# A change to a kernel

A Trainium2 kernel in raw Bass. Each change is traced through the code before it is run; then its result is given, and at the end why.

## The inputs

From the reference program:

~~~python
kernel_name = 'mk_adaln_ffn_d4_seqx_r8_746b77'
~~~

The reference program's inputs, by name, type and shape:

~~~text
x: float32 [64, 32, 512]
itok_B_8_3872: int32 [64]
itok_B_1_14: int32 [64]
itok_B_0_7: int32 [64]
itok_B_9_3973: int32 [64]
L0_cond_log_dt: float32 [32]
L0_cond_C: float32 [32, 64, 2]
L0_cond_log_A_real: float32 [32, 64]
L0_cond_A_imag: float32 [32, 64]
L0_cond_D: float32 [32]
L0_ffn_weight_fp8: float8_e4m3fn [512, 512]
L0_ffn_weight_scale: float32 [1]
L1_cond_weight: float32 [16, 512, 512]
L1_ffn_w1: float32 [1376, 512]
L1_ffn_w2: float32 [1376, 512]
L1_ffn_w3: float32 [512, 1376]
L2_cond_W: float32 [512, 512]
L2_cond_Wr: float32 [8, 512]
L2_cond_A: float32 [8, 16, 512]
L2_cond_B: float32 [8, 512, 16]
L2_ffn_Wq: float32 [64, 512]
L2_ffn_Wr: float32 [48, 64]
L2_ffn_aux_keys: float32 [128, 64]
L2_ffn_aux_values: float32 [128, 512]
L2_ffn_Wvd: float32 [32, 512]
L2_ffn_Wvu: float32 [512, 32]
L2_ffn_Wu1: float32 [128, 512]
L2_ffn_bu1: float32 [128]
L2_ffn_Wu2: float32 [1, 128]
L2_ffn_bu2: float32 [1]
L2_ffn_gate_w1: float32 []
L2_ffn_gate_bias: float32 []
L2_ffn_log_rel: float32 [128]
L3_cond_conv_w: float32 [1, 1, 5]
L3_ffn_W: float32 [512, 512]
L3_ffn_b: float32 [512]
L3_ffn_A: float32 [512, 32]
L3_ffn_Bmat: float32 [32, 512]
L3_ffn_LiMEs: float32 [8, 32]
~~~

## The kernel

This version passes the check below. Parts that the changes do not touch are left out, as marked.

~~~python
import numpy as np
import concourse.bass as bass
from concourse import mybir
from contextlib import ExitStack
f32 = mybir.dt.float32
f16 = mybir.dt.float16
bf16 = mybir.dt.bfloat16
i32 = mybir.dt.int32
u8 = mybir.dt.uint8
u16 = mybir.dt.uint16
ALU = mybir.AluOpType
ACT = mybir.ActivationFunctionType
AX = mybir.AxisListType
P = 128
NB, S, D = 64, 32, 512
TOK = NB * S
DC = D // P
TB = 4
# ... lines 19 to 21 left out
MODES = 64
LA, LC = 16, 32
# ... lines 24 to 41 left out
CMULT = LC + LA
# ... lines 43 to 49 left out
STEEP = 2.0 ** 40
ROUND = float(1.5 * 2 ** 23)
LOG2E = float(np.log2(np.e))
LN2_HI = float(np.float32(0.693359375))
LN2_LO = float(np.log(2.0) - 0.693359375)
TWO_PI = 2 * np.pi
# ... lines 56 to 58 left out
C_ID = 0
C_MUL = C_ID + P
# ... lines 61 to 63 left out
C_BND = C_PCOL + 1
C_COLS = C_BND + len(BOUNDS)
# ... lines 66 to 76 left out
def build(nc, A, out):
    ctx = ExitStack()
    with ctx:
# ... lines 80 to 84 left out
        X = sb("X", [P, DC, TOK])
# ... lines 86 to 102 left out
        both = [wf[:, wl0 + o * 2 * HL:wl0 + (o + 1) * 2 * HL] for wf, o in ((w1f, 0), (w1f, 1), (w1f, 2), (w2f, 0))]
        rest = w2f[:, wl0 + 2 * HL:wl0 + 2 * HL + DC * 2 * HR].rearrange("p (k m h) -> p k m h", k=DC, m=2)
        cst = sb("cst", [P, C_COLS])
# ... lines 106 to 113 left out
        NTR = LC + 2 * LA
        trig = w1f[:, 0:S * NTR].rearrange("p (h m) -> p h m", h=S)
        dec = w1f[:, S * NTR:S * (NTR + CMULT)].rearrange("p (h m) -> p h m", h=S)
# ... lines 117 to 125 left out
        sm = w2f[:, n0:n0 + 32 * S].rearrange("p (k h) -> p k h", h=S)
# ... lines 127 to 272 left out
        hi64 = slice(YM, P)
        diag = w2f[hi64, 2048:4096]
        sl, lg3, pr3, mk3, tp3, tm3 = (w2f[:, 4096 + 128 * i:4096 + 128 * i + k * 8].rearrange("p (t k) -> p t k", t=8)
                                       for i, k in enumerate([16, 8, 8, 8, 8, 8]))
# ... lines 277 to 290 left out
        lv = sb("lv", [P, TT])
        lvs = sb("lvs", [P, 2])
        lrn = sb("lrn", [P, TT])
# ... lines 294 to 300 stand in the diff
                p_prep a_v1 p_v2 p_lg d_gl a_ge d_gate p_ha a_ha p_gx d_hg p_c2 a_c2 g_xc
                p_tr d_st p_q a_q p_gup a_gu p_lr a_lr p_sc d_am a_pr a_lv p_lv a_sg d_un a_gt
                d_pn p_pt a_pt p_aux d_x3 p_za a_zt d_yd d_ys a_yg d_gex p_gb a_g d_zg p_sl d_mx g_mx d_lg3 a_e3 d_th a_mk
# ... lines 304 to 326 left out
        def normed(eng, u):
            if u == 0:
                eng.wait_ge(s["g_nrm"], 1)
            else:
                eng.wait_ge(s["d_nrm"], u)
# ... lines 332 to 352 left out
        def quant_dests(u):
            kind, c = UNITS[u]
            out_, n = [], QB[u]
            if kind == 1:
                h = HCH[c]
                for m, wf in enumerate((w1f, w2f)):
# ... lines 359 to 368 left out
            rows = slice(g * 2 * P + q, (g + 1) * 2 * P, 2)
            for m, c0 in enumerate(range(0, NH, 4)):
# ... lines 371 to 379 left out
        def done_step(p, kind, o):
            return NPROD * p + PRODUCTS.index((kind, o)) + 1
        def out_done(name, p, o):
            return 2 * OH * p + OH * ["M1", "C10"].index(name) + o + 1
        def tok(tb):
            return slice(tb * TW, (tb + 1) * TW)
        def tile(tb, t):
            return slice(tb * TW + t * P, tb * TW + (t + 1) * P)
        @block.sync
        def _(sp):
# ... lines 390 to 401 stand in the diff
            sp.dma_start(wsc[:, :], A["w0scale"].partition_broadcast(P)).then_inc(s["l_w0"], 16)
            sp.wait_ge(s["g_dsk"], 1)
            for q in range(4):
                sp.dma_start(sm[q * 32:q * 32 + 1, 5, 0:HQ], A["Dskip"][q * HQ:(q + 1) * HQ].rearrange("(a h) -> a h", a=1)
                             ).then_inc(s["l_dsk"], 16)
            for c in range(DC):
                sp.dma_start(uc[:, c, :], A["xconv"][c]).then_inc(s["l_u"], 16)
            def load_unit(u):
                kind, c = UNITS[u]
                if u >= 2:
                    sp.wait_ge(s["m_ready"], 15 * (u - 1))
# ... lines 413 to 419 left out
                else:
                    g, q = c // 2, c % 2
                    o = q * (2 * HID - HALF)
                    for k in range(2):
                        cols = slice(k * HALF // 2, (k + 1) * HALF // 2)
# ... lines 425 to 431 stand in the diff
            kr = kv[:, PAD:KROW].rearrange("h (a c) -> a h c", a=LA)
            sp.wait_ge(s["d_k"], 1)
            for q in range(4):
                sp.dma_start(kr[:, q * HQ:(q + 1) * HQ, :], ksb[q * 32:q * 32 + LA, :, :]).then_inc(s[f"l_kp{q}"], 16)
            sp.wait_ge(s["l_kpz"], 16)
            for g in range(HG):
# ... lines 438 to 441 left out
                    sp.wait_ge(s[f"l_kp{g * GH // HQ}"], 16)
                sp.dma_start(strips[g % NS], bass.AP(kpad, g * GH * KROW + 1, [[1, P], [KROW, GH], [1, D]])
                             ).then_inc(s[f"l_strip{g % NS}"], 16)
# ... lines 445 to 450 stand in the diff
                sp.wait_ge(s["d_x1"], (tb + 1) * DC)
                sp.dma_start(xkeep.ap()[:, :, tok(tb)], X[:, :, tok(tb)]).then_inc(s["l_keep"], 16)
            def load_adapter(a):
                w = a % NWS
                if w == 2:
                    sp.dma_start(w3f[:, 2 * DC * D:2 * DC * D + (DC - 1) * D].rearrange("p (c o) -> p c o", c=DC - 1),
                                 A["wa"][a][0:(DC - 1) * P, :].rearrange("(c p) o -> p c o", p=P)).then_inc(s["l_wa2"], 16)
                    sp.dma_start(wb, A["wa"][a][(DC - 1) * P:, :]).then_inc(s["l_wa2"], 16)
# ... lines 459 to 489 left out
            sp.wait_ge(s["m_ready"], 15 * NU)
            for dst, name in ((l2a, "l2a"), (l2u, "wu1"), (l2q, "wq"), (wvd, "wvd")):
                sp.dma_start(dst, A[name].rearrange("(c p) o -> p c o", p=P)).then_inc(s["l_late"], 16)
            sp.dma_start(l2b, A["l2b"]).then_inc(s["l_late"], 16)
            sp.wait_ge(s["p_qt"], QB[NU])
            sp.wait_ge(s["p_gu"], TB * NH)
            sp.dma_start(l2w, A["l2w"].rearrange("(c p) o -> p c o", p=P)).then_inc(s["l_late"], 16)
            sp.dma_start(avT, A["avT"].rearrange("(c p) o -> p c o", p=P)).then_inc(s["l_prep"], 16)
            sp.dma_start(wvu, A["wvu"]).then_inc(s["l_prep"], 16)
            sp.dma_start(aT, A["l3aT"]).then_inc(s["l_prep"], 16)
            sp.wait_ge(s["p_down"], done_step(1, "1", OH - 1))
            sp.wait_ge(s["d_mix"], MIX["T1", 1])
            sp.wait_ge(s["l_keep"], 16 * TB)
            for tb in range(TB):
                sp.dma_start(X[:, :, tok(tb)], xkeep.ap()[:, :, tok(tb)]).then_inc(s["l_back"], 16)
            sp.wait_ge(s["p_down"], done_step(1, "5", OH - 1))
            sp.dma_start(wz[:, :, ZA:YM], A["l3a"].rearrange("(c p) o -> p c o", p=P)).then_inc(s["l_l3"], 16)
# ... lines 507 to 510 left out
            sp.dma_start(l3w, A["l3w"].rearrange("(c p) o -> p c o", p=P)).then_inc(s["l_l3w"], 16)
            sp.wait_ge(s["a_zt"], TB)
            sp.wait_ge(s["d_ys"], 1)
            for oc in range(DC):
                sp.dma_start(zq[oc * RANK:(oc + 1) * RANK, :], zt[ZA:YM, :]).then_inc(s["l_zq"], 16)
            for n in range(TB * DC):
                tb, oc = n // DC, n % DC
                sp.wait_ge(s["d_o"], n + 1)
                sp.dma_start(out[oc * P:(oc + 1) * P, tok(tb)], results[n]).then_inc(s["l_out"], 16)
            sp.wait_ge(s["l_out"], 16 * TB * DC)
        @block.gpsimd
        def _(pool):
            nc.gpsimd.memset(sm[:, 5, :], 0.0).then_inc(s["g_dsk"], 1)
# ... lines 524 to 529 stand in the diff
                             (kk[BOT:BOT + 1, 0:NSLOT], A["log_rel"].partition_broadcast(1)),
                             (bu1[:, :], A["bu1"].rearrange("(n a) -> n a", a=1)), (wu2[:, :], A["wu2"]),
                             (gsc[:, 0:1], A["gate_w1"].partition_broadcast(P)),
                             (gsc[:, 1:2], A["gate_bias"].partition_broadcast(P)),
                             (gsc[:, 2:3], A["bu2"].partition_broadcast(P)),
                             (b3[:, :], A["b3"]), (b8[:, :], A["b3row"][0:E].partition_broadcast(P)),
                             (lim[:, :], A["lim"]), (limT[:, :], A["limT"]),
                             (cw[hi64, :], A["conv_w"].partition_broadcast(NB)),
                             (lc_i[hi64, :], A["len3"].rearrange("(n a) -> n a", a=1))):
                pool.dma_start(dst, src).then_inc(s["l_sml"], 16)
# ... lines 540 to 545 stand in the diff
            h, w = unit_shape(0)
            pool.wait_ge(s["d_rmx"], 1)
            r = raw[0:h, 0, 0:w].rearrange("p (n k) -> p n k", k=BLK)
            nc.gpsimd.tensor_tensor(r, r, rmax[0:h, 0:w // BLK].unsqueeze(2).to_broadcast([h, w // BLK, BLK]),
                                    ALU.mult).then_inc(s["g_nrm"], 1)
# ... lines 551 to 554 left out
            pool.sem_inc(s["g_xs"], g0 - GB + 1)
            for i, b in enumerate(first):
                pool.tensor_copy(Y[:, :, (g0 + i) * S:(g0 + i + 1) * S], X[:, :, bass.ds(b * S, S)]).then_inc(s["g_xs"], 1)
            with pool.Fori((g0 + 14) // 4, NB // 4) as t:
                bs = [pool.value_load(order[0:1, bass.ds(t * 4 + i, 1)], min_val=0, max_val=NB - 1) for i in range(4)]
                for i, b in enumerate(bs):
                    pool.tensor_copy(Y[:, :, bass.ds(t * (4 * S) + i * S, S)], X[:, :, bass.ds(b * S, S)]).then_inc(s["g_xs"], 1)
            nc.gpsimd.memset(Yp[:, DC * TOK:], 0.0).then_inc(s["g_xs"], GB)
            pool.wait_ge(s["l_back"], 16 * TB)
            for tb in range(TB - 2):
                pool.wait_ge(s["d_mix"], MIX["C21" if tb == 0 else "C12", 0, OH - 1])
                with pool.Fori(0, TW // S // 4) as t:
                    bs = [pool.value_load(order[0:1, bass.ds(t * 4 + (tb * (TW // S) + i), 1)], min_val=0, max_val=NB - 1)
                          for i in range(4)]
                    for i, b in enumerate(bs):
                        pool.tensor_tensor(X[:, :, bass.ds(b * S, S)], X[:, :, bass.ds(b * S, S)],
                                           fo[tb][:, :, bass.ds(t * (4 * S) + i * S, S)], ALU.add
                                           ).then_inc(s["g_x2"], 1)
            pool.wait_ge(s["p_down"], done_step(1, "5", OH - 1))
            nc.gpsimd.memset(wz[:, :, 2 * E:ZA], 0.0).then_inc(s["g_pad"], 1)
            for tb in range(TB):
                pool.wait_ge(s["a_c2"], tb + 1)
                pool.wait_ge(s["p_c2"], tb + 1)
                nc.gpsimd.tensor_tensor(X[:, :, tok(tb)], X[:, :, tok(tb)], Y[:, :, tok(tb)], ALU.add
                                        ).then_inc(s["g_xc"], 1)
            pool.wait_ge(s["d_mx"], 1)
            nc.gpsimd.partition_all_reduce(gm2, mx2, P, bass.bass_isa.ReduceOp.absmax).then_inc(s["g_mx"], 1)
# ... lines 582 to 595 stand in the diff
                normed(act, u)
                if m >= 2:
                    act.wait_ge(s["m_used"], m - 1)
                nc.scalar.activation(above[0:h, m % 2, 0:w], raw[0:h, u % 2, 0:w], ACT.Relu,
                                     scale=STEEP, bias=cst[0:h, C_BND + i:C_BND + i + 1]).then_inc(s["m_ready"], 1)
            def evac_quant(u):
                for m, pairs in enumerate(quant_dests(u)):
# ... lines 603 to 619 left out
            for i, b in enumerate(first):
                act.activation(Y[:, :, (GX + i) * S:(GX + i + 1) * S], X[:, :, bass.ds(b * S, S)], ACT.Copy
                               ).then_inc(s["a_xs"], 1)
            evac_quant(1)
            for a in range(ADAPT):
                for k in parts_of(K_AD, a, K_FFN0[-1]):
                    level(k)
                lo, hi = bounds[a:a + 2]
# ... lines 628 to 636 left out
            def layer1_out(p):
                for o in range(OH):
                    act.wait_ge(s["p_down"], done_step(p, "1", o))
                    if p:
                        act.wait_ge(s["d_mix"], MIX["U3", p - 1, o])
                    nc.scalar.activation(u1[o], ps[:, BANK1["1"] + o, :], ACT.Copy).then_inc(s["a_out1"], 1)
                for o in range(OH):
                    act.wait_ge(s["p_c10"], OH * p + o + 1)
                    if p:
                        act.wait_ge(s["d_mix"], MIX["T4", p])
                    nc.scalar.activation(fo[2 * p + 1][:, OH + o, :], ps[:, BANK1["c"] + o, :], ACT.Copy).then_inc(s["a_out1"], 1)
# ... lines 648 to 666 left out
            act.wait_ge(s["m_used"], 15 * NU)
            nc.scalar.activation(v1, ps[0:VB, 5, 0:NSLOT], ACT.Copy).then_inc(s["a_v1"], 1)
            nc.scalar.activation(rk, ps[0:RDIM, 4, 0:NSLOT], ACT.Copy, scale=float(RDIM ** -0.5)).then_inc(s["a_rk"], 1)
            nc.scalar.activation(wrn, ps[0:RDIM, 4, NSLOT:NSLOT + BOT], ACT.Copy).then_inc(s["a_rk"], 1)
            act.wait_ge(s["p_w16"], 1)
            nc.scalar.activation(wz[:, :, E:2 * E], ps[:, 6, 0:DC * E].rearrange("p (c e) -> p c e", c=DC),
                                 ACT.Copy).then_inc(s["a_w16"], 1)
            act.wait_ge(s["p_v2"], 1)
            nc.scalar.activation(v2, ps[:, 7, :], ACT.Copy).then_inc(s["a_v2"], 1)
            nc.scalar.activation(v2T, ps[:, 5, :].rearrange("p (c k) -> p c k", c=DC), ACT.Copy).then_inc(s["a_v2"], 1)
            act.wait_ge(s["p_rke"], 1)
            nc.scalar.activation(kk[0:BOT, 0:NSLOT], ps[0:BOT, 4, 256:256 + NSLOT], ACT.Copy).then_inc(s["a_kk"], 1)
            act.wait_ge(s["d_x2"], NB)
            act.wait_ge(s["g_x2"], NB // 2)
            def logits(tb):
                act.wait_ge(s["p_lgt"], tb + 1)
                if tb:
                    act.wait_ge(s["p_lg"], tb)
                nc.scalar.activation(lgT, ps[:, 1, 0:P], ACT.Copy).then_inc(s["a_lgt"], 1)
            def rank_in(tb):
# ... lines 687 to 691 left out
                nc.scalar.activation(ge, ge, ACT.Exp).then_inc(s["a_ge"], 1)
            logits(0)
            rank_in(0)
            act.wait_ge(s["p_va"], 1)
            nc.scalar.activation(va, ps[:, 3, 0:P], ACT.Copy).then_inc(s["a_va"], 1)
            for tb in range(TB):
# ... lines 698 to 700 left out
                nc.scalar.activation(Y[:, :, tok(tb)], ps[:, 4:8, :], ACT.Copy).then_inc(s["a_c2"], 1)
# ... lines 702 to 718 left out
                for t in range(NT):
                    k = tb * NT + t
                    nc.scalar.activation(PR[:, k, :], am[:, t, :], ACT.Exp, bias=nmx[:, t:t + 1],
                                         accum_out=den[:, k:k + 1]).then_inc(s["a_pr"], 1)
            act.wait_ge(s["d_un"], 1)
            nc.scalar.activation(gq[:, 2, :], gq[:, 1, :], ACT.Sigmoid, scale=gsc[:, 0:1], bias=gsc[:, 1:2]
                                 ).then_inc(s["a_gt"], 1)
            def turned(tb):
                act.wait_ge(s["p_pt"], tb + 1)
                nc.scalar.activation(PT[:, tok(tb)], ps[:, 4 + tb % 2, :], ACT.Copy).then_inc(s["a_pt"], 1)
            def slices(tb):
                act.wait_ge(s["p_za"], tb + 1)
                nc.scalar.activation(zt[:, tok(tb)], ps[0:YM, tb, :], ACT.Copy).then_inc(s["a_zt"], 1)
# ... lines 732 to 739 left out
            for tb in range(TB):
                act.wait_ge(s["p_gb"], tb + 1)
                nc.scalar.activation(G[:, tok(tb)], ps[:, tb % 2, :], ACT.Copy).then_inc(s["a_g"], 1)
            act.wait_ge(s["d_lg3"], 1)
            nc.scalar.activation(pr3, lg3, ACT.Exp).then_inc(s["a_e3"], 1)
            act.wait_ge(s["d_th"], 1)
            nc.scalar.activation(mk3, mk3, ACT.Sigmoid, scale=2.0).then_inc(s["a_mk"], 1)
            for k in range(2):
                act.wait_ge(s["p_wt"], k + 1)
                nc.scalar.activation(wT[:, k * 512:(k + 1) * 512], ps[0:E, k, :], ACT.Copy).then_inc(s["a_wt"], 1)
        @block.tensor
        def _(pe):
# ... lines 752 to 757 stand in the diff
                    h = q * HQ + i
                    last = mm(ps[q * 32:q * 32 + LA, 6, i * LC:(i + 1) * LC], pc[:, h, :], trig[:, h, 0:LC], True, True)
            last.then_inc(s["p_k"], 1)
            pe.wait_ge(s["l_cst"], 16)
            pe.wait_ge(s["d_ones"], 1)
            pe.wait_ge(s["d_oneh"], 1)
            mm(ps[0:1, 5, 0:NB], cst[0:NB, C_PCOL:C_PCOL + 1], oneh[:, 0:NB], True, True)
            mm(ps[0:1, 5, NB:NB + ADAPT + 1], ones[0:NB, 0:1], oneh[:, NB:], True, True).then_inc(s["p_ord"], 1)
            def turn_unit(u):
# ... lines 767 to 776 left out
                else:
                    o = (c % 2) * (HALF - HID)
                    for m, c0 in enumerate(range(0, NH, 4)):
                        groups.append([(ps[0:HCH[i], QBANK[n + m], (i - c0) * P:(i - c0 + 1) * P],
                                        acc[:, o + i * P:o + i * P + HCH[i]], P) for i in range(c0, min(c0 + 4, NH))])
                for m, group in enumerate(groups):
# ... lines 783 to 791 left out
            pe.wait_ge(s["l_u"], 16 * DC)
# ... lines 793 to 825 left out
            for a in range(ADAPT):
                lo, hi = bounds[a:a + 2]
                pe.wait_ge(s[f"l_wa{a % NWS}"], WSINC[a % NWS] * (a // NWS + 1))
                with pe.If(lo < hi), pe.Fori(lo, hi) as g:
                    t = pe.value_load(order[0:1, bass.ds(g + (NB + ADAPT + 1), 1)], min_val=0, max_val=NB - 1)
                    pe.wait_ge(s["d_xs"], GX)
                    pe.wait_ge(s["a_xs"], GA)
                    pe.wait_ge(s["ad_out"], g + 1)
                    pe.wait_ge(s["g_xs"], t + 1)
# ... lines 835 to 842 left out
            pe.wait_ge(s["ad_out"], hi + NG)
# ... lines 844 to 865 left out
            def step(p, kind, o):
                lo, hi = 2 * p, 2 * p + 1
                oc, oh = slice(o * P, (o + 1) * P), slice((OH + o) * P, (OH + o + 1) * P)
                rest = None
                if kind == "1":
                    if p:
                        pe.wait_ge(s["d_mix"], MIX["U2", p - 1, o])
                    pe.wait_ge(s["d_h"], 1 + max(UPS.index((lo, c)) for c in range(NH)))
                    terms = [(A11[:, k, oc], H[lo, k]) for k in range(KH)]
                elif kind == "2":
                    if p:
                        pe.wait_ge(s["a_out1"], out_done("C10", p - 1, o))
                    terms = [(A12[:, k, oc], H[lo, KH + k]) for k in range(KH)]
                    rest = (oc, lo)
                elif kind == "6":
                    if p:
                        pe.wait_ge(s["d_mix"], MIX["C21", p - 1, o])
                    pe.wait_ge(s["d_mix"], MIX["T2", p])
                    terms = [(S2[:, k, oc], T2[k]) for k in range(KH)]
                elif kind == "3":
                    pe.wait_ge(s["d_mix"], MIX["C12", p - 1, o] if p else MIX["S4"])
                    pe.wait_ge(s["d_h"], 1 + max(UPS.index((hi, c)) for c in range(NH)))
                    terms = [(S4[k][:, oc], H[hi, KH + k]) for k in range(KH)]
                    rest = (oc, hi)
                elif kind == "7":
                    pe.wait_ge(s["d_mix"], MIX["C11", p, o])
                    mm(ps[:, BANK1["c"] + o, :], W3T[0:HCH[-1], NH - 1, oh], H[hi, NH - 1][0:HCH[-1], :], True, True
                       ).then_inc(s["p_c10"], 1)
                    pe.wait_ge(s["a_out1"], out_done("M1", p, o))
                    pe.wait_ge(s["d_mix"], MIX["T3", p])
                    terms = [(A21[:, k, oc], H[hi, k]) for k in range(KH)]
                elif kind == "5":
                    pe.wait_ge(s["d_mix"], MIX["U1", p, o])
                    terms = [(S1[:, k, oc], T1[k]) for k in range(KH)]
                else:
                    pe.wait_ge(s["d_mix"], MIX["C22", p, o])
# ... lines 902 to 910 left out
            def prepare():
                pe.wait_ge(s["l_sml"], NSML)
                pe.wait_ge(s["l_prep"], 48)
                pe.wait_ge(s["l_late"], 16 * 6)
                pe.wait_ge(s["a_out1"], out_done("C10", NP - 1, OH - 1))
                pe.wait_ge(s["d_mix"], MIX["U2", NP - 1, OH - 1])
# ... lines 917 to 923 left out
                last.then_inc(s["p_w16"], 1)
            def prepare_values():
# ... lines 926 to 930 left out
                pe.wait_ge(s["a_rk"], 2)
                mm(ps[0:BOT, 4, 256:256 + NSLOT], wrn, rk, True, True).then_inc(s["p_rke"], 1)
# ... lines 933 to 944 left out
            pe.wait_ge(s["g_x2"], NB // 2)
            def logits(tb):
# ... lines 947 to 951 left out
                last.then_inc(s["p_lgt"], 1)
# ... lines 953 to 956 left out
            def turn_logits(tb):
                pe.wait_ge(s["a_lgt"], tb + 1)
# ... lines 959 to 970 left out
            for tb in range(TB):
                for oc in range(DC):
# ... lines 973 to 979 left out
                    else:
                        pe.wait_ge(s["a_kk"], 1)
                        pe.wait_ge(s["a_w16"], 1)
                        pe.wait_ge(s["a_v2"], 2)
                    for c in range(DC):
                        mm(ps[:, 4 + oc, :], l2w[:, c, oc * P:(oc + 1) * P], X[:, c, tok(tb)], c == 0, False)
                if tb == 0:
                    pe.wait_ge(s["d_wz"], 2)
                    pe.wait_ge(s["l_l3"], 16)
                    pe.wait_ge(s["g_pad"], 1)
                    for c in range(DC):
                        last = mm(ps[:, 3, 0:P], v2T[:, c, :], wz[:, c, :], c == 0, c == DC - 1)
                    last.then_inc(s["p_va"], 1)
# ... lines 993 to 1014 left out
                pe.wait_ge(s["a_lgt"], min(tb + 2, TB))
# ... lines 1016 to 1024 left out
                for t in range(NT):
                    if t == 0:
                        pe.wait_ge(s["d_st"], NT * tb) if tb else pe.wait_ge(s["a_va"], 1)
# ... lines 1028 to 1035 left out
                pe.wait_ge(s["d_ak"], 1)
# ... lines 1037 to 1045 left out
            def slices_aux(tb):
                pe.wait_ge(s["a_pt"], tb + 1)
                mm(ps[:, tb, :], va, PT[:, tok(tb)], False, True).then_inc(s["p_za"], 1)
# ... lines 1049 to 1066 left out
            def aux(n):
# ... lines 1068 to 1070 left out
                mm(ps[:, BANKS_AUX[n % 4], :], v2[:, oc * P:(oc + 1) * P], PT[:, tok(tb)], True, True).then_inc(s["p_aux"], 1)
            for n in range(2 * DC):
                aux(n)
            pe.wait_ge(s["l_l3w"], 16)
            def base(n):
# ... lines 1076 to 1080 left out
                elif n < 6:
                    pe.wait_ge(s["d_x3"], TB * DC - 4 + BANKS_AUX.index(BANKS3[n]) + 1)
# ... lines 1083 to 1088 left out
            def spread_gates(tb):
# ... lines 1090 to 1095 left out
                for k, half in ((0, slice(YM, P)), (1, slice(0, YM))):
                    mm(ps[:, k, :], ones[half, :], gex[tb + k], True, True).then_inc(s["p_gb"], 1)
# ... lines 1098 to 1102 left out
            def lift(n):
# ... lines 1104 to 1106 left out
                mm(ps[:, BANKS3[n % 8], :], bm4[g, :], zq[g, tok(tb)], False, True).then_inc(s["p_o"], 1)
# ... lines 1108 to 1139 left out
        def _(dve):
            V = nc.vector
            count = [0]
            def link(ins):
                count[0] += 1
                ins.then_inc(s["v_step"], 1)
                dve.wait_ge(s["v_step"], count[0])
            def tt(o, a, b, op):
                link(V.tensor_tensor(o, a, b, op))
            def ts(o, a, x, y, op0, op1):
                link(V.tensor_scalar(o, a, x, y, op0, op1))
            def stt(o, a, x, b, op0, op1):
                link(V.scalar_tensor_tensor(out=o, in0=a, scalar=x, in1=b, op0=op0, op1=op1))
# ... lines 1153 to 1166 stand in the diff
                    stt(p, p, c, r, ALU.add, ALU.mult)
                ts(sc_.bitcast(i32), k, 127.0, float(2 ** 23), ALU.add, ALU.mult)
                tt(p, p, sc_, ALU.mult)
# ... lines 1170 to 1236 stand in the diff
            V.tensor_tensor(ksb, ps[:, 6, 0:HQ * LC].rearrange("p (h c) -> p h c", c=LC), kdk, ALU.add).then_inc(s["d_k"], 1)
            dve.wait_ge(s["l_ids"], 32)
            link(V.tensor_copy(idc[:, :], idc_i[:, :]))
            link(V.tensor_copy(keyr[:, :], idr_i[:, :]))
            ts(idc[:, :], idc[:, :], 0.0, float(ADAPT - 1), ALU.max, ALU.min)
            ts(keyr[:, :], keyr[:, :], 0.0, float(ADAPT - 1), ALU.max, ALU.min)
            stt(keyc[:, :], idc[:, :], float(NB), cst[0:NB, C_PCOL:C_PCOL + 1], ALU.mult, ALU.add)
            stt(keyr[:, :], keyr[:, :], float(NB), cst[0:NB, C_IOTA:C_IOTA + NB], ALU.mult, ALU.add)
            link(V.tensor_scalar(below[:, :], keyr[:, :], keyc[:, 0:1], None, ALU.is_lt))
            link(V.reduce_sum(rank[:, :], below[:, :], AX.X))
            link(V.tensor_scalar(oneh[:, 0:NB], cst[0:NB, C_IOTA:C_IOTA + NB], rank[:, 0:1], None, ALU.is_equal))
            V.tensor_scalar(oneh[:, NB:], cst[0:NB, C_IOTA:C_IOTA + ADAPT + 1], idc[:, 0:1], None, ALU.is_gt
                            ).then_inc(s["d_oneh"], 1)
            def start_unit(u):
# ... lines 1251 to 1257 left out
                link(V.tensor_reduce(am_, r, AX.X, ALU.max, apply_absolute_value=True))
                link(V.tensor_scalar(rmax[0:h, 0:nb], am_, 0.0, None, ALU.is_equal))
                tt(rmax[0:h, 0:nb], rmax[0:h, 0:nb], am_, ALU.add)
                V.reciprocal(rmax[0:h, 0:nb], rmax[0:h, 0:nb]).then_inc(s["d_rmx"], 1)
                dve.wait_ge(s["d_rmx"], u + 1)
                if u == 0:
                    return
                V.tensor_tensor(r, r, rmax[0:h, 0:nb].unsqueeze(2).to_broadcast([h, nb, BLK]), ALU.mult
                                ).then_inc(s["d_nrm"], 1)
                normed(dve, u)
            def level(m):
# ... lines 1269 to 1278 left out
                dve.wait_ge(s["m_ready"], m + 1)
                src = above[0:h, m % 2, 0:w]
                if i == 0:
                    V.tensor_scalar(ac, src, float(STEPS[0]), float(NF4[0]), ALU.min, ALU.add
                                    ).then_inc(s["m_used"], 1)
                else:
                    V.scalar_tensor_tensor(out=ac, in0=src, scalar=float(STEPS[i]), in1=ac,
                                           op0=ALU.min, op1=ALU.add).then_inc(s["m_used"], 1)
                dve.wait_ge(s["m_used"], m + 1)
# ... lines 1288 to 1300 left out
            dve.wait_ge(s["l_w0"], 32)
# ... lines 1302 to 1308 left out
            n_, m_, w_, e_ = (cnt[:, i, :] for i in range(4))
            link(V.tensor_copy(gord[:, 0:ADAPT + 1], ps[0:1, 5, NB:NB + ADAPT + 1]))
            tt(n_, gord[:, 1:ADAPT + 1], gord[:, 0:ADAPT], ALU.subtract)
            ts(m_, n_, 1.0 / GB, 0.5 - 0.5 / GB, ALU.mult, ALU.add)
            ts(m_, m_, ROUND, None, ALU.add, ALU.bypass)
            ts(m_, m_, ROUND, None, ALU.subtract, ALU.bypass)
# ... lines 1315 to 1317 left out
            while step < ADAPT:
                link(V.tensor_copy(w_, gord[:, 1:ADAPT + 1]))
                tt(gord[:, 1 + step:ADAPT + 1], w_[:, step:], w_[:, 0:ADAPT - step], ALU.add)
                step *= 2
            giota = cst[0:1, C_IOTA:C_IOTA + NGR]
            tt(gmat[:, :, :], giota.unsqueeze(2).to_broadcast([1, NGR, ADAPT]),
               gord[:, 1:ADAPT + 1].unsqueeze(1).to_broadcast([1, NGR, ADAPT]), ALU.is_ge)
            stt(e_, m_, -float(GB), n_, ALU.mult, ALU.add)
            tt(gmat[:, :, :], gmat[:, :, :], cnt[:, 3:4, :].to_broadcast([1, NGR, ADAPT]), ALU.mult)
            link(V.tensor_reduce(gord[:, ADAPT + 1:], gmat[:, :, :], AX.X, ALU.add))
            stt(gord[:, ADAPT + 1:], giota, float(GB), gord[:, ADAPT + 1:], ALU.mult, ALU.add)
            V.tensor_copy(order[:, NB:], gord[:, :]).then_inc(s["d_ord"], 1)
            dve.wait_ge(s["l_len"], 32)
            link(V.tensor_copy(lenf[:, :, :], leni[:, :, :]))
            for c in range(DC):
                link(V.tensor_scalar(mnat[:, c, :], lenf[:, 0, :], cst[:, C_L + c:C_L + c + 1], None, ALU.is_gt))
            for g in range(HG):
# ... lines 1335 to 1341 stand in the diff
                    first = [dve.value_load(order[0:1, i:i + 1], min_val=0, max_val=NB - 1) for i in range(GX)]
                for k in parts_of(K_FFN0, n, K_CONV[-1]):
                    level(k)
                dve.wait_ge(s["p_ffn0"], n + 1)
                V.scalar_tensor_tensor(out=X[:, oc, tok(tb)], in0=ps[:, BANKS0[n % len(BANKS0)], :], scalar=wsc[:, 0:1],
                                       in1=X[:, oc, tok(tb)], op0=ALU.mult, op1=ALU.add).then_inc(s["d_x1"], 1)
            dve.wait_ge(s["d_x1"], TB * DC)
            for i, b in enumerate(first):
                dve.tensor_copy(Y[:, :, i * S:(i + 1) * S], X[:, :, bass.ds(b * S, S)]).then_inc(s["d_xs"], 1)
            dve.wait_ge(s["d_conv"], HG)
            for c in range(DC):
                link(V.tensor_scalar(mnat[:, c, :], lenf[:, 1, :], cst[:, C_L + c:C_L + c + 1], None, ALU.is_gt))
# ... lines 1354 to 1356 left out
            def hidden(n):
# ... lines 1358 to 1361 left out
                if n == X_FIRST:
                    dve.wait_ge(s["l_keep"], 16 * TB)
                    dve.wait_ge(s["a_xs"], GA)
                    dve.wait_ge(s["g_xs"], NB - GB + 1)
# ... lines 1366 to 1396 left out
            def mix(o, a, b, op):
                V.tensor_tensor(o, a, b, op).then_inc(s["d_mix"], 1)
            def sums1(p):
                lo, hi = 2 * p, 2 * p + 1
# ... lines 1401 to 1404 left out
                dve.wait_ge(s["d_mix"], MIX["T1", p])
# ... lines 1406 to 1410 left out
            def sums4(p):
                dve.wait_ge(s["p_down"], done_step(p, "2", OH - 1))
                dve.wait_ge(s["d_mix"], MIX["T2", p])
# ... lines 1414 to 1417 left out
            def first_sums(p):
                for o in range(OH):
                    dve.wait_ge(s["a_out1"], out_done("M1", p, o))
                    dve.wait_ge(s["p_down"], done_step(p, "2", o))
                    mix(fo[2 * p][:, o, :], u1[o], read("2", o), ALU.add)
            def middle_sums(p):
                for o in range(OH):
                    dve.wait_ge(s["p_down"], done_step(p, "6", o))
                    dve.wait_ge(s["d_mix"], MIX["C11", p, o])
                    mix(u1[o], u1[o], read("6", o), ALU.add)
                load_places(TB - 2 + p)
                for o in range(OH):
                    dve.wait_ge(s["p_down"], done_step(p, "7", o))
                    dve.wait_ge(s["d_mix"], MIX["U1", p, o])
                    mix(fo[2 * p][:, OH + o, :], u1[o], read("7", o), ALU.add)
            def last_sums(p, o):
                c12, c22 = fo[2 * p + 1][:, o, :], fo[2 * p + 1][:, OH + o, :]
                dve.wait_ge(s["p_down"], done_step(p, "5", o))
                dve.wait_ge(s["a_out1"], out_done("C10", p, o))
                dve.wait_ge(s["d_mix"], MIX["U2", p, o])
                mix(c12, u1[o], read("5", o), ALU.add)
                mix(c22, c22, fo[2 * p][:, OH + o, :], ALU.add)
                dve.wait_ge(s["d_mix"], MIX["V2", p, o])
# ... lines 1441 to 1446 left out
            dve.wait_ge(s["d_mix"], MIX["S1"])
# ... lines 1448 to 1468 left out
            dve.wait_ge(s["d_mix"], MIX_N)
            dve.wait_ge(s["l_back"], 16 * TB)
# ... lines 1471 to 1476 left out
            dve.wait_ge(s["g_x2"], NB // 2)
# ... lines 1478 to 1483 left out
            V.tensor_scalar(akT[0:BOT, :], akT[0:BOT, :], float(BOT ** -0.5), None, ALU.mult).then_inc(s["d_ak"], 1)
# ... lines 1485 to 1505 left out
            V.tensor_copy(wz[:, :, YM:], mnat[:, :, :]).then_inc(s["d_wz"], 1)
            dve.wait_ge(s["l_l3w"], 16)
            V.tensor_copy(wz[:, :, 0:E], l3w[:, :, 0:E]).then_inc(s["d_wz"], 1)
            for tb in range(TB):
# ... lines 1510 to 1534 left out
                V.tensor_reduce(nmx, am, AX.X, ALU.max, negate=True).then_inc(s["d_am"], 1)
# ... lines 1536 to 1661 left out
    arrays, A = {}, {}
# ... lines 1663 to 1665 left out
        A[name] = nc.dram_tensor(f"in_{name}", a.shape, _mybir.dt.from_np(a.dtype), kind="ExternalInput").ap()
# ... lines 1667 to 1670 left out
~~~

## The check

Each version is built for the chip and then run in the instruction-level simulator with its race detector on. The run must end, and the outputs must be finite and agree with the reference within bounds. A version can fail by a data race, a semaphore race, a deadlock, NaN or inf, wrong values, a read of memory that it has not written, or a refusal by the build. The simulator fills memory that was never written with NaN and refuses most reads of bytes that still belong to an earlier tile. The race detector takes semaphore waits and drains, with what follows from them, as order. Queue order serves between TensorE's matmuls and transposes, except in the row-tile case below; on another engine it does not order a compute instruction's write after an earlier compute instruction's read, whatever the distance. It also counts as data races, when nothing orders them, two engines on one PSUM bank and 32-partition quadrant, reads included; two matmuls from different row tiles of one tiling mode into one bank and quadrant; and two Pool instructions in which different Q7 cores both read or both write the same 16 partitions, the cores being counted from each operand's start partition. A wait on an engine's compute instruction covers its earlier compute instructions. Most reads of SBUF or PSUM bytes last written under another tensor's name are refused, padding included.

## Change 1, to the kernel above

~~~diff
--- before.py
+++ after.py
@@ -294,7 +294,7 @@
         den = sb("den", [P, TT])
         gq = sb("gq", [P, 6, TT])
         s = {}
-        for n in """l_zq g_xs a_xs d_nrm m_ready m_used g_nrm d_xs p_w16 a_rk a_v2 p_rke a_kk g_pad d_wz p_va a_va p_lgt a_lgt l_l3 a_w16 d_w16 d_ak d_rmx g_x2 l_cst l_s4 l_s5 l_w0 l_u l_x l_len l_ids l_kpz l_kp0 l_kp1 l_kp2 l_kp3 l_dsk g_dsk d_kz l_keep l_back l_strip0 l_strip1 l_strip2 l_strip3 l_strip4 l_raw0 l_raw1 l_wa0 l_wa1 l_wa2 l_wa3 l_late l_prep l_l3w p_c10 d_mix a_out1
+        for n in """l_zq g_xs a_xs d_nrm m_ready m_used g_nrm d_xs p_w16 a_rk a_v2 p_rke a_kk g_pad d_wz p_va a_va p_lgt a_lgt l_l3 a_w16 d_w16 d_ak d_rmx g_x2 l_cst l_s4 l_s5 l_w0 l_u l_x l_len l_ids l_kpz l_kp0 l_kp1 l_kp2 l_kp3 l_dsk g_dsk d_kz l_keep l_back l_strip0 l_strip1 l_strip2 l_strip3 l_strip4 l_raw0 l_raw1 l_wa0 l_wa1 l_wa2 l_wa3 l_late l_prep l_l3w p_c10 d_mix a_out1 l_aim g_dec g_c
                 l_sml l_diag l_bm l_out d_sl
                 v_step d_ones d_zp0 d_ang a_ang d_pp p_k d_k d_w0 p_conv d_conv p_ffn0 d_x1
                 d_oneh p_ord d_ord p_ad ad_out  d_dq p_qt a_qt p_gu a_silu d_h p_down d_x2
@@ -390,12 +390,11 @@
             halves = [slice(half * MODES, (half + 1) * MODES) for half in range(2)]
             sp.dma_start(sm[:, 0, :], A["log_dt"].partition_broadcast(P)).then_inc(s["l_s4"], 16)
             for r in halves:
-                sp.dma_start(sm[r, 1, :], A["log_A_real"]).then_inc(s["l_s4"], 16)
-                sp.dma_start(sm[r, 2, :], A["A_imag"]).then_inc(s["l_s4"], 16)
+                sp.dma_start(sm[r, 8, :], A["A_imag"]).then_inc(s["l_aim"], 16)
             sp.dma_start(cst[:, :], A["const"]).then_inc(s["l_cst"], 16)
-            for r in halves:
-                sp.dma_start(sm[r, 3, :], A["C_re"]).then_inc(s["l_s5"], 16)
-                sp.dma_start(sm[r, 4, :], A["C_im"]).then_inc(s["l_s5"], 16)
+            for i, r in enumerate(halves):
+                sp.dma_start(sm[r, 3 + i, :], A["C_re"]).then_inc(s["l_s5"], 16)
+                sp.dma_start(sm[r, 4 - i, :], A["C_im"]).then_inc(s["l_s5"], 16)
             sp.dma_start(leni[:, 0, :], A["len0"].partition_broadcast(P)).then_inc(s["l_len"], 16)
             sp.dma_start(leni[:, 1, :], A["len3"].partition_broadcast(P)).then_inc(s["l_len"], 16)
             sp.dma_start(w0u, A["w0"].bitcast(u8).rearrange("(c p) o -> p c o", p=P)).then_inc(s["l_w0"], 16)
@@ -425,7 +424,9 @@
                         sp.dma_start(slot[:, cols], A["w3"][g * P:(g + 1) * P, o + cols.start:o + cols.stop]
                                      ).then_inc(got, 16)
             load_unit(0)
-            sp.dma_start(X[:, :, :], A["xT"].rearrange("(c p) n -> p c n", p=P)).then_inc(s["l_x"], 16)
+            def load_x(tb):
+                sp.dma_start(X[:, :, tok(tb)], A["xT"].rearrange("(c p) n -> p c n", p=P)[:, :, tok(tb)]).then_inc(s["l_x"], 16)
+            load_x(0)
             kv = kpad.ap()
             sp.wait_ge(s["d_zp0"], 1)
             sp.dma_start(kv[:, 0:PAD], zpad).then_inc(s["l_kpz"], 16)
@@ -445,6 +446,8 @@
                 if g == NS - 1:
                     sp.wait_ge(s["d_w0"], 1)
                     load_unit(1)
+                if g in (7, 10, 13):
+                    load_x((7, 10, 13).index(g) + 1)
                 for u in units_between(K_CONV[g - NS - 1] if g > NS else 0, K_CONV[g - NS]) if g >= NS else []:
                     load_unit(u + 2)
             def keep(tb):
@@ -524,6 +527,22 @@
             nc.gpsimd.memset(kdk, 0.0).then_inc(s["g_dsk"], 1)
             pool.dma_start(idc_i[:, :], A["ids"].rearrange("(n a) -> n a", a=1)).then_inc(s["l_ids"], 16)
             pool.dma_start(idr_i[:, :], A["ids"].partition_broadcast(NB)).then_inc(s["l_ids"], 16)
+            pool.wait_ge(s["l_cst"], 16)
+            pool.wait_ge(s["d_ang"], 1)
+            nc.gpsimd.tensor_tensor(dec, sm[:, 17, :].unsqueeze(2).to_broadcast([P, S, CMULT]),
+                                    cst[:, C_MUL:C_MUL + CMULT].unsqueeze(1).to_broadcast([P, S, CMULT]),
+                                    ALU.mult).then_inc(s["g_dec"], 1)
+            pool.wait_ge(s["l_s5"], 64)
+            pool.wait_ge(s["l_aim"], 32)
+            pool.wait_ge(s["g_dec"], 1)
+            nc.gpsimd.tensor_scalar(sm[MODES:P, 3, :], sm[MODES:P, 3, :], -1.0, None, ALU.mult).then_inc(s["g_c"], 1)
+            pool.wait_ge(s["g_c"], 1)
+            root = sm[:, 7:9, :]
+            nc.gpsimd.tensor_tensor(sm[:, 20:22, :], sm[:, 3:4, :].to_broadcast([P, 2, S]), root, ALU.mult).then_inc(s["g_c"], 1)
+            nc.gpsimd.tensor_tensor(sm[:, 22:24, :], sm[:, 4:5, :].to_broadcast([P, 2, S]), root, ALU.mult).then_inc(s["g_c"], 1)
+            pool.wait_ge(s["g_c"], 3)
+            nc.gpsimd.tensor_tensor(sm[:, 24, :], sm[:, 20, :], sm[:, 23, :], ALU.subtract).then_inc(s["g_c"], 1)
+            nc.gpsimd.tensor_tensor(sm[:, 25, :], sm[:, 21, :], sm[:, 22, :], ALU.add).then_inc(s["g_c"], 1)
             for dst, src in ((l2r[:, :, :], A["wr"].rearrange("(c p) o -> p c o", p=P)), (rq48[:, :], A["wrq"]),
                              (akT[0:BOT, :], A["akT"]),
                              (akT[BOT:BOT + 1, :], A["log_rel"].partition_broadcast(1)),
@@ -540,6 +559,8 @@
             for q in range(4):
                 src = A["lang"][q]
                 pool.dma_start(lan_i[q * S:(q + 1) * S, :], src.partition_broadcast(S)).then_inc(s["l_sml"], 16)
+            pool.wait_ge(s["a_ang"], 4)
+            nc.gpsimd.tensor_tensor(trig[:, :, 0:LC], trig[:, :, 0:LC], dec[:, :, 0:LC], ALU.mult).then_inc(s["g_dec"], 1)
             pool.wait_ge(s["l_dsk"], 64)
             pool.wait_ge(s["g_dsk"], 2)
             nc.gpsimd.tensor_copy(kdk[:, :, 0], sm[:, 5, 0:HQ]).then_inc(s["g_dsk"], 1)
@@ -582,14 +603,16 @@
         NSML = 16 * 20
         @block.scalar
         def _(act):
-            act.wait_ge(s["d_ang"], 1)
-            nc.scalar.activation(dec, dec, ACT.Exp).then_inc(s["a_ang"], 1)
+            for half in range(2):
+                act.dma_start(sm[half * MODES:(half + 1) * MODES, 1, :], A["log_A_real"]).then_inc(s["l_s4"], 16)
+            act.wait_ge(s["d_ang"], 2)
             turn1 = float(np.float32(2 * 3.1415925))
-            nc.scalar.activation(sm[:, 10, :], sm[:, 13, :], ACT.Sin, scale=-turn1).then_inc(s["a_ang"], 1)
-            nc.scalar.activation(sm[:, 11, :], sm[:, 8, :], ACT.Sin, scale=turn1).then_inc(s["a_ang"], 1)
-            nc.scalar.activation(sm[:, 12, :], sm[:, 8, :], ACT.Sin, scale=turn1 / 2).then_inc(s["a_ang"], 1)
-            act.wait_ge(s["d_ang"], 2)
+            nc.scalar.activation(sm[:, 11, :], sm[:, 10, :], ACT.Sin, scale=turn1).then_inc(s["a_ang"], 1)
+            nc.scalar.activation(sm[:, 12, :], sm[:, 10, :], ACT.Sin, scale=turn1 / 2).then_inc(s["a_ang"], 1)
+            act.wait_ge(s["d_ang"], 3)
             nc.scalar.activation(trig, whole, ACT.Sin, scale=-turn1).then_inc(s["a_ang"], 1)
+            act.wait_ge(s["g_dec"], 1)
+            nc.scalar.activation(dec, dec, ACT.Exp, scale=-1.0).then_inc(s["a_ang"], 1)
             def level(m):
                 u, i = divmod(m, LEV)
                 h, w = unit_shape(u)
@@ -752,6 +775,7 @@
             def mm(o, l, r, start, stop, **kw):
                 return nc.tensor.matmul(o, l, r, start=start, stop=stop, **kw)
             pe.wait_ge(s["d_pp"], 1)
+            pe.wait_ge(s["g_dec"], 2)
             pe.wait_ge(s["d_kz"], 1)
             for i in range(HQ):
                 for q in range(4):
@@ -1153,14 +1177,12 @@
             V.memset(ones[:, :], 1.0).then_inc(s["d_ones"], 1)
             V.memset(zpad, 0.0).then_inc(s["d_zp0"], 1)
             V.memset(ps[:, 6, 0:HQ * LC], 0.0).then_inc(s["d_kz"], 1)
-            dve.wait_ge(s["l_s4"], 80)
-            sl_ = [sm[:, i, :] for i in range(32)]
-            ldt, lar, aim, cre, cim = sl_[0:5]
-            def expm1(x, y, one, w):
+            dve.wait_ge(s["l_s4"], 48)
+            def expm1(x, y, one, w, sign=1):
                 k, r, p, sc_ = w
-                ts(k, x, LOG2E, ROUND, ALU.mult, ALU.add)
+                ts(k, x, sign * LOG2E, ROUND, ALU.mult, ALU.add)
                 ts(k, k, ROUND, -126.0, ALU.subtract, ALU.max)
-                stt(r, k, -LN2_HI, x, ALU.mult, ALU.add)
+                stt(r, k, -LN2_HI, x, ALU.mult, ALU.add if sign > 0 else ALU.subtract)
                 stt(r, k, -LN2_LO, r, ALU.mult, ALU.add)
                 ts(p, r, 1.0 / 40320, None, ALU.mult, ALU.bypass)
                 for c in (1.0 / 5040, 1.0 / 720, 1.0 / 120, 1.0 / 24, 1.0 / 6, 0.5, 1.0):
@@ -1170,67 +1192,53 @@
                 if one:
                     ts(sc_, sc_, -1.0, None, ALU.add, ALU.bypass)
                 tt(y, p, sc_, ALU.add)
-            two = sm[:, 0:2, :]
-            expm1(two, sm[:, 6:8, :], False, [sm[:, 8 + 2 * i:10 + 2 * i, :] for i in range(4)])
-            dt_, are = sl_[6], sl_[7]
-            ts(are, are, -1.0, None, ALU.mult, ALU.bypass)
-            a_, b_ = sl_[16], sl_[17]
-            tt(a_, are, dt_, ALU.mult)
-            tt(b_, aim, dt_, ALU.mult)
-            f_, n_ = sl_[8], sl_[13]
+            def pair(i):
+                return sm[:, i:i + 2, :]
+            def twice(i):
+                return sm[:, i:i + 1, :].to_broadcast([P, 2, S])
+            expm1(pair(0), pair(6), False, [pair(9 + 2 * i) for i in range(4)])
+            root = pair(7)
+            dve.wait_ge(s["l_aim"], 32)
+            V.tensor_tensor(pair(17), root, twice(6), ALU.mult).then_inc(s["d_ang"], 1)
+            dve.wait_ge(s["d_ang"], 1)
+            a_, b_, n_, f_ = (sm[:, i, :] for i in (17, 18, 9, 10))
             ts(n_, b_, float(1 / TWO_PI), ROUND, ALU.mult, ALU.add)
             ts(n_, n_, ROUND, None, ALU.subtract, ALU.bypass)
             for c in (PI_A, PI_B, PI_C):
                 stt(b_, n_, -c, b_, ALU.mult, ALU.add)
-            ts(f_, b_, float(1 / TWO_PI), None, ALU.mult, ALU.bypass)
-            ts(sl_[9], f_, 0.25, None, ALU.add, ALU.bypass)
-            ts(n_, sl_[9], ROUND, None, ALU.add, ALU.bypass)
-            stt(n_, n_, ROUND, sl_[9], ALU.subtract, ALU.subtract)
+            V.tensor_scalar(f_, b_, float(1 / TWO_PI), None, ALU.mult).then_inc(s["d_ang"], 1)
+            dve.wait_ge(s["d_ang"], 2)
             dve.wait_ge(s["l_cst"], 16)
             mul = cst[:, C_MUL:C_MUL + CMULT].unsqueeze(1).to_broadcast([P, S, CMULT])
-            V.tensor_tensor(dec, a_.unsqueeze(2).to_broadcast([P, S, CMULT]), mul, ALU.mult).then_inc(s["d_ang"], 1)
             tt(trig[:, :, 0:CMULT], f_.unsqueeze(2).to_broadcast([P, S, CMULT]), mul, ALU.mult)
             ts(trig[:, :, CMULT:], trig[:, :, LC:CMULT], 0.25, None, ALU.add, ALU.bypass)
             ts(trig[0:MODES, :, 0:LC], trig[0:MODES, :, 0:LC], 0.25, None, ALU.add, ALU.bypass)
             ts(whole, trig, ROUND, None, ALU.add, ALU.bypass)
             V.scalar_tensor_tensor(out=whole, in0=whole, scalar=ROUND, in1=trig, op0=ALU.subtract, op1=ALU.subtract
                                    ).then_inc(s["d_ang"], 1)
-            expm1(a_, sl_[18], True, [sl_[19], sl_[20], sl_[21], sl_[22]])
-            em1 = sl_[18]
-            dve.wait_ge(s["a_ang"], 4)
-            dve.wait_ge(s["l_s5"], 64)
-            cb, sb_, hb = sl_[10], sl_[11], sl_[12]
-            t1, t2, zr, zi, dn, rr, ri, yr, yi, cr, ci = sl_[19:30]
-            tt(t1, em1, cb, ALU.mult)
-            stt(t2, hb, -2.0, hb, ALU.mult, ALU.mult)
-            tt(zr, t1, t2, ALU.add)
+            em1, sb_, hb = (sm[:, i, :] for i in (19, 11, 12))
+            expm1(a_, em1, True, [sm[:, i, :] for i in (13, 14, 15, 16)], -1)
+            stt(pair(0), root, 0.5, root, ALU.mult, ALU.mult)
+            tt(sm[:, 2, :], sm[:, 0, :], sm[:, 1, :], ALU.add)
+            link(V.reciprocal(sm[:, 2, :], sm[:, 2, :]))
+            dve.wait_ge(s["a_ang"], 2)
+            drop, zr, zi = (sm[:, i, :] for i in (13, 26, 27))
+            stt(drop, hb, -2.0, hb, ALU.mult, ALU.mult)
+            stt(zr, drop, 1.0, em1, ALU.add, ALU.mult)
+            tt(zr, zr, drop, ALU.add)
             stt(zi, em1, 1.0, sb_, ALU.add, ALU.mult)
-            tt(t1, are, are, ALU.mult)
-            tt(t2, aim, aim, ALU.mult)
-            tt(dn, t1, t2, ALU.add)
-            link(V.reciprocal(dn, dn))
-            tt(rr, are, dn, ALU.mult)
-            stt(ri, aim, -1.0, dn, ALU.mult, ALU.mult)
-            def cmul(xr, xi, ar, ai, br, bi):
-                tt(t1, ar, br, ALU.mult)
-                tt(t2, ai, bi, ALU.mult)
-                tt(xr, t1, t2, ALU.subtract)
-                tt(t1, ar, bi, ALU.mult)
-                tt(t2, ai, br, ALU.mult)
-                tt(xi, t1, t2, ALU.add)
-            cmul(yr, yi, cre, cim, zr, zi)
-            cmul(cr, ci, yr, yi, rr, ri)
-            al, be = sl_[30], sl_[31]
-            lo, hi = slice(0, MODES), slice(MODES, P)
-            ts(al[lo], cr[lo], 2.0, None, ALU.mult, ALU.bypass)
-            ts(al[hi], ci[hi], -2.0, None, ALU.mult, ALU.bypass)
-            ts(be[lo], ci[lo], -2.0, None, ALU.mult, ALU.bypass)
-            ts(be[hi], cr[hi], -2.0, None, ALU.mult, ALU.bypass)
-            dve.wait_ge(s["a_ang"], 5)
-            tt(trig[:, :, 0:LC], trig[:, :, 0:LC], dec[:, :, 0:LC], ALU.mult)
+            dve.wait_ge(s["g_c"], 5)
+            tt(pair(28), twice(24), pair(26), ALU.mult)
+            tt(pair(30), twice(25), pair(26), ALU.mult)
+            tt(sm[:, 14, :], sm[:, 31, :], sm[:, 28, :], ALU.subtract)
+            tt(sm[:, 15, :], sm[:, 29, :], sm[:, 30, :], ALU.add)
+            tt(pair(30), pair(14), twice(2), ALU.mult)
+            al, be = sm[:, 30, :], sm[:, 31, :]
+            dve.wait_ge(s["a_ang"], 3)
             tt(pc, trig[:, :, CMULT:], al.unsqueeze(2).to_broadcast([P, S, LA]), ALU.mult)
             tt(pq, trig[:, :, LC:CMULT], be.unsqueeze(2).to_broadcast([P, S, LA]), ALU.mult)
             tt(pc, pc, pq, ALU.add)
+            dve.wait_ge(s["a_ang"], 4)
             V.tensor_tensor(pc, pc, dec[:, :, LC:], ALU.mult).then_inc(s["d_pp"], 1)
             dve.wait_ge(s["p_k"], 1)
             dve.wait_ge(s["g_dsk"], 3)
@@ -1335,7 +1343,7 @@
                 for k in parts_of(K_CONV, g):
                     level(k)
                 conv_out(g)
-            dve.wait_ge(s["l_x"], 16)
+            dve.wait_ge(s["l_x"], 16 * TB)
             for n in range(TB * DC):
                 tb, oc = n // DC, n % DC
                 if n == (TB - 1) * DC:
~~~

### Trace

1. The diff, in order.
   - Semaphores `l_aim g_dec g_c` are added.
   - SP loads `A_imag` to `sm` slot 8, and C_re/C_im to slots 3/4, swapped on the upper 64 partitions.
   - The X load becomes four `load_x` calls: one at the old place, three at g = 7, 10, 13.
   - Pool gets the `dec` product, the `sm` 3 and 20–25 products, and later `trig *= dec`.
   - ACT issues the log_A_real DMAs to slot 1; its activations are reordered and the cosine is dropped.
   - PE waits `g_dec` 2.
   - DVE is rewritten over slots 0–31. It waits `l_x` 16*TB.

2. DMA counts. `l_s4` gets 16 from log_dt plus 2*16 from ACT, and DVE waits 48, the full total. `l_aim` gets 32, and both waiters ask 32. `l_s5` gets 64, and Pool waits 64. `l_x` gets 4*16 = 64, and DVE waits 64. Every wait is for a complete total, so two queues sharing `l_s4` leave no ambiguous partial value. ACT and SP are the HWDGE issuers in the Trainium skill's "DMA: Bandwidth & Descriptors", so the ACT DMA is legal.

3. First expm1: input slots 0–1, output 6–7, scratch 9–10, 11–12, 13–14, 15–16. Does scratch hit the A_imag DMA in slot 8? No, it is skipped. After this, slot 6 = dt, 7 = exp(lar) = -Re A, 8 = Im A. `pair(17)` follows `l_aim` 32: 17 = 7*6 = -a, 18 = 8*6 = b. `wait_ge(s["d_ang"], 1)` follows before b is used.

4. `d_ang` reaches 1 at pair(17), 2 at `f_` (slot 10), 3 at `whole`. Pool waits 1 and reads 17, which DVE does not rewrite; `b_` in 18 is changed, but Pool does not read 18. ACT waits 2 and writes 11 and 12; the second expm1 uses 19 and 13–16. Slot 10 has no later writer here. Disjoint.

5. `a_ang`: slot 11 →1, slot 12 →2, `trig` →3, `dec` →4. DVE waits 2 before reading `hb` and `sb_`, 3 before `trig[LC:]`, 4 before `dec[LC:]`. ACT waits `g_dec` 1 before the in-place Exp. Pool waits `a_ang` 4 before `trig[:, :, 0:LC]`, then `g_dec` reaches 2 and PE waits for it. Could ACT's wait of 1 be met by the second increment? That one needs a_ang 4, which comes after. Closed.

6. Pool chain. `tensor_scalar` on 64:128 has its cores counted from 64, so cores 0–3 touch partitions that cores 4–7 touch in full-height instructions. The Trainium skill's "GPSIMD Engine Reference" says consecutive Pool instructions do not form a barrier. Before it, `wait_ge(s["g_dec"], 1)` covers the product and the earlier memsets. After it, `wait_ge(s["g_c"], 1)` holds. Slots 20–23 bring g_c to 3, which is waited. Slots 24 and 25 bring it to 5, which DVE waits. The next compute instruction after them is full height and waits `a_ang` 4. No operand is in PSUM.

7. Initialised bytes: slot 2 no longer has a DMA. `tt(sm[:, 2, :], sm[:, 0, :], sm[:, 1, :])` writes it before the reciprocal. Slots 0 and 1 are rewritten by the stt after expm1 finished reading them. Slots 13–16 are reused as drop, 14 and 15 only after link-ordered instructions on the same engine. Slots 26/27 are written before pair(26) is read.

8. Algebra, lower half: with R = root7 + i·root8, 1/A = -R/|A|². Slots 24/25 = Re and Im of C·R: 20-23 = cre·r7 - cim·r8, and 21+22 = cre·r8 + cim·r7. Correct. z: drop = -2hb² = cos b - 1; zr = (drop+1)em1 + drop, equal to em1·cos b + drop. zi = (em1+1)sin b. Slots 28, 29 = 24·zr, 24·zi; 30, 31 = 25·zr, 25·zi. Slot 14 = 31-28 = -Re(CRz), slot 15 = 29+30 = Im(CRz). Slot 2 = 1/(0.5|A|²) = 2/|A|². So al = -2Re(CRz)/|A|² = 2Re c, and be = 2Im(CRz)/|A|² = -2Im c. Both match the old lower rows.

9. Upper half: i = 1 puts C_re in slot 4 and C_im in slot 3; Pool negates slot 3, giving -cim + i·cre = iC. Then al = 2Re(ic) = -2Im c and be = -2Im(ic) = -2Re c, equal to the old `al[hi]`, `be[hi]`.

10. Signs of the exponentials: slot 17 is now -a. In expm1 with sign -1, k = round(-x·log2e), r = -k·LN2_HI - x: the argument is a. `dec` holds the positive product and Exp takes scale -1.0, giving exp(a·m). Slots 11 and 12 use f, as the old slot 8 did.

11. Removed waits. DVE's `l_s5` wait is replaced by g_c 5, since Pool waited 64. ACT's level uses `cst` as bias; formerly d_ang 1 followed `l_cst`. Now ACT waits d_ang 3, whose increment comes after `dve.wait_ge(s["l_cst"], 16)`. Pool waits `l_cst` itself. The order holds.

12. Does Pool's late read of `trig`/`dec` meet later tenants of w1f? PE waits `g_dec` 2 before the kernel matmuls, DVE waits `p_k`, and SP's strips wait `d_k`, so that path covers Pool. Between a_ang 3 and `p_k`, DVE writes `pc` and `pq`, whose placement is left out. Formerly the multiply of `trig` by `dec[:, :, 0:LC]` preceded them on DVE. If `pq` lay over `dec[:, :, 0:LC]` there would be a race; no printed line puts it there. `pc` cannot lie over trig 0:LC, since PE reads both.

13. Cycles. Pool's first wait on DVE is d_ang 1, which needs `l_s4` 48 and `l_aim` 32. SP issues its part before its `g_dsk` 1 wait, and ACT issues first thing. Pool increments g_dsk 1 with its first memset, before any wait. DVE at g_c 5 needs only DMAs and d_ang 1. ACT at g_dec 1 needs the same. Pool at a_ang 4 needs d_ang 3, issued before DVE's g_c wait. No cycle. The `l_sml` DMAs issue later, but the printed consumer `prepare` still waits `NSML`.

14. `load_x` trips: tb 0 before the strips, 1 to 3 at g = 7, 10, 13. This needs HG ≥ 14; its definition is left out. Each writes X[:, :, 512·tb to 512·tb+512), and the four cover 2048 columns. The first X update waits for all 64. The old load was unsynchronised at the earlier point, and `d_x1` updates come after the wait, so later slices meet no printed writer. SP at those g waits only for conv progress, which does not need `l_x`.

15. Weighing. The new semaphores have complete counts, the algebra matches on both halves, and every new producer is waited. The riskiest new access is Pool's `trig *= dec` beside DVE, closed by `a_ang` 4 and PE's `g_dec` 2. The residue is the hidden placement of `pq` and the value of HG. The forecast is a pass.

Verdict before the run: it passes the check (chance of passing: 83 in 100).

### Result

The version passed the check.

## Why change 1 passed

A near version failed with a data race:

~~~text
RaceCondition: Serialization hazard (Pool instruction with Q7 core 4 reading SBUF partitions 64-79 then Pool instruction with Q7 core 0 reading SBUF partitions 64-79): the earlier instruction is Pool instruction #10 and engine Pool is only synchronized with Pool instructions through #4 when the current instruction issues; two Q7 cores both reading, or both writing, the same 16 SBUF partitions at the same time can corrupt data and hang the Pool engine (seen on trn2 hardware). Make the Pool engine wait for the earlier instruction's completion before it issues the current one.
Earlier instruction:
[cut]
~~~

From that version to this one:

~~~diff
--- before.py
+++ after.py
@@ -535,4 +535,5 @@
             pool.wait_ge(s["l_s5"], 64)
             pool.wait_ge(s["l_aim"], 32)
+            pool.wait_ge(s["g_dec"], 1)
             nc.gpsimd.tensor_scalar(sm[MODES:P, 3, :], sm[MODES:P, 3, :], -1.0, None, ALU.mult).then_inc(s["g_c"], 1)
             pool.wait_ge(s["g_c"], 1)
~~~

The easiest place to break is Pool's `tensor_scalar(sm[MODES:P, 3, :], ...)`. Its operand starts at partition 64, so Q7 core 0 serves partitions 64–79. In the full-height instruction before it, the `dec` product, core 4 serves that block.

The rule comes from the check and the message: two cores may not both read, or both write, the same 16 partitions without a wait on completion. The Trainium skill, "GPSIMD Engine Reference", adds that consecutive Pool instructions are not a barrier between cores.

The line that keeps it right is `pool.wait_ge(s["g_dec"], 1)`, placed after the `l_s5` and `l_aim` waits. The product is the instruction that carries `.then_inc(s["g_dec"], 1)`.

The near version lacked only that line. Its message names core 4 reading 64–79, then core 0 reading 64–79, with Pool known complete only through instruction #4. The text naming the earlier instruction, #10, is cut, but it is the product: the only Pool compute instructions before the product are two memsets, which read nothing, and the added wait is on the product's own increment. The waits on `l_s5` and `l_aim` order DMAs, not Pool's own work.

On the other side, `pool.wait_ge(s["g_c"], 1)` holds back the full-height products of slots 20–23 until the half-height negation is complete.

On a chip. No chip run of this version is shown, and a pass in the simulator leaves that open.

The trace in hindsight. The forecast was right. Step 6 decided it: it counted the cores from partition 64, saw cores 0–3 meet the blocks of cores 4–7, and closed both sides with `g_dec` 1 and `g_c` 1. Step 15 ranked Pool's `trig` multiply as the riskiest access; the near run shows that the half-height negation was a fault one line away.

Steps 12 and 14 rested on left-out lines: where `pq` lies, and whether HG is at least 14. The pass settles both for the simulator. Recounted: `l_s4` 16 + 32 = 48, `l_x` 4 × 16 = 64, `g_c` 1 + 2 + 2 = 5.

To carry over. When work moves to Pool and one operand starts at a partition other than 0, count the Q7 cores from that start and check for a wait on Pool's own completion both before and after it. DMA waits in between do not supply one where the engine that issued those DMAs had not itself waited for that Pool work, as with `l_s5` and `l_aim` here.
